# A change to a kernel

A Trainium2 kernel in Tile for eight cores. Each change is traced through the code before it is run; then its result is given, and at the end why.

## The inputs

From the reference program:

~~~python
kernel_name = 'mk_adj_resnorm_d4_adj_r2_861291'
~~~

The reference program's inputs, by name, type and shape, before any split over the cores:

~~~text
x: bfloat16 [8, 1024, 128]
adj: bfloat16 [8, 1024, 1024]
L0_gnn_weight: bfloat16 [256, 128]
L0_gnn_bias: bfloat16 [128]
L1_gnn_w_se: bfloat16 [3, 128]
L1_gnn_b_se: bfloat16 [3]
L1_gnn_conv1_w: bfloat16 [128, 128, 1]
L1_gnn_bn1_g: bfloat16 [128]
L1_gnn_bn1_b: bfloat16 [128]
L1_gnn_bn1_m: bfloat16 [128]
L1_gnn_bn1_v: bfloat16 [128]
L1_gnn_conv2_w: bfloat16 [128, 128, 17]
L1_gnn_bn2_g: bfloat16 [128]
L1_gnn_bn2_b: bfloat16 [128]
L1_gnn_bn2_m: bfloat16 [128]
L1_gnn_bn2_v: bfloat16 [128]
L1_gnn_w_msg: bfloat16 [128, 128]
L1_gnn_b_msg: bfloat16 [128]
L1_gnn_w_ih: bfloat16 [384, 256]
L1_gnn_b_ih: bfloat16 [384]
L1_gnn_w_hh: bfloat16 [384, 128]
L1_gnn_b_hh: bfloat16 [384]
L2_gnn_W_proj: bfloat16 [128, 128]
L2_gnn_a_w: bfloat16 [1, 65]
L2_gnn_bias: bfloat16 [128]
L3_gnn_W: bfloat16 [128, 128]
L3_gnn_conv_w: bfloat16 [4]
L3_gnn_conv_b: bfloat16 [1]
~~~

## The kernel

This version passes the check below. Lines that stand in the diff are not repeated here, as marked.

~~~python
import concourse.tile as tile
from concourse import bass, mybir
from concourse.masks import make_identity
F32 = mybir.dt.float32
BF = mybir.dt.bfloat16
ALU = mybir.AluOpType
ACT = mybir.ActivationFunctionType
LN_EPS = 1e-5
T = 8
P = 128
N = 1024
def input_shard_spec():
    graph = ("core_a", "core_b", "hbm")
    return {"x": (graph, None, None), "adj": (graph, None, None)}
def kernel(tc: tile.TileContext, ins: dict, outs: list) -> None:
    nc = tc.nc
    with (
        tc.sbuf_pool(name="sb", bufs=1) as sb,
        tc.sbuf_pool(name="wk", bufs=3) as wk,
        tc.psum_pool(name="pbig", bufs=3) as pbig,
        tc.psum_pool(name="pacc", bufs=2) as pacc,
        nc.allow_non_contiguous_dma(reason="small weight vectors"),
    ):
        build(nc, tc, ins, outs, sb, wk, pbig, pacc)
# ... lines 25 to 64 stand in the diff
    nc.sync.dma_start(out=wmsg[:], in_=ins["L1_gnn_w_msg"])
    wih = sb.tile([P, 3, 256], BF, name="wih")
    nc.sync.dma_start(out=wih[:], in_=ins["L1_gnn_w_ih"].rearrange("(a p) k -> p a k", p=P))
    whh = sb.tile([P, 3, P], BF, name="whh")
    nc.sync.dma_start(out=whh[:], in_=ins["L1_gnn_w_hh"].rearrange("(a p) k -> p a k", p=P))
    wproj = sb.tile([P, P], BF, name="wproj")
# ... lines 71 to 159 stand in the diff
        [whh[:, a, :] for a in range(3)] + [wproj[:], w3[:]]
    for i, s_ in enumerate(srcs):
        PE.transpose(pb[:, blk(i)], s_, ident[:])
    wT = sb.tile([P, 13, P], BF, name="wT")
# ... lines 164 to 201 stand in the diff
    V.tensor_scalar(out=sel[:, 0:18].rearrange("p (a b) -> p a b", b=3), in0=i3.broadcast_to([3, 6, 3]),
                    scalar1=-2.0, scalar2=None, op0=ALU.mult)
    for c, n in ((32, 6), (64, 3), (105, 3)):
        V.tensor_copy(out=sel[:, c:c + 3 * n].rearrange("p (a b) -> p a b", b=3), in_=i3.broadcast_to([3, n, 3]))
    crow = sb.tile([1, 3, P], BF, name="crow")
    G.memset(crow[:], 0.0)
    for k, c, n in ((0, 6, 6), (0, 15, 3), (0, 35, 3), (0, 41, 6), (0, 67, 6), (0, 108, 6),
                    (1, 15, 3), (1, 44, 3), (1, 70, 3), (1, 111, 3)):
        G.memset(crow[:, k, c:c + n], -1.0)
    G.memset(crow[:, 2, 73:82], 1.0)
# ... lines 212 to 219 stand in the diff
    V.tensor_copy(out=wrep[:], in_=ps[:, 128:256])
    perm = sb.tile([P, P], BF, name="perm")
# ... lines 222 to 415 stand in the diff
~~~

## The check

Each version is built for the chip and then run in the instruction-level simulator with its race detector on. The run must end, and the outputs must be finite and agree with the reference within bounds. A version can fail by a data race, a semaphore race, a deadlock, NaN or inf, wrong values, a read of memory that it has not written, or a refusal by the build. The simulator fills memory that was never written with NaN and refuses most reads of bytes that still belong to an earlier tile. Tile gives a tile its slot at its first write; tiles of one tag take their slots in the order in which the code first writes them, while other ready work may be reordered; a deadlock over slots is found when the kernel is built.

## Change 1, to the kernel above

~~~diff
--- before.py
+++ after.py
@@ -25,40 +25,53 @@
 def build(nc, tc, ins, outs, sb, wk, pbig, pacc):
     ins = {k: v[:] for k, v in ins.items()}
     V, S, G, PE = nc.vector, nc.scalar, nc.gpsimd, nc.tensor
+    order = {mybir.EngineType.PE, mybir.EngineType.Activation, mybir.EngineType.DVE, mybir.EngineType.Pool,
+             mybir.EngineType.SP}
+    mine = sb.tile([P, T, P], BF, name="mine")
+    with tc.manual_schedule(engines=order):
+        compute(nc, tc, ins, sb, wk, pbig, pacc, mine)
+    every = sb.tile([P, 8, T, P], BF, name="every")
+    with tc.collective(replica_groups=[list(range(8))], shared_outs=[every[:]], sems=1) as cc:
+        (recv,) = cc.sems
+        cc.remote_dma_broadcast_einops(every[:], mine[:], remote_sem=recv, repeat="R p t f -> S p R t f")
+        cc.wait_inc(recv, 16, acquire=[every[:]])
+    for r in range(8):
+        nc.sync.dma_start(out=outs[0][r].rearrange("(p t) d -> p t d", t=T), in_=every[:, r])
+def compute(nc, tc, ins, sb, wk, pbig, pacc, mine):
+    V, S, G, PE = nc.vector, nc.scalar, nc.gpsimd, nc.tensor
     def big():
         return pbig.tile([P, 1024], F32, name="big")
     def acc():
         return pacc.tile([P, 512], F32, name="acc")
     def blk(i):
         return slice(i * P, (i + 1) * P)
+    def half(k):
+        return slice(512 * k, 512 * k + 512)
+    def mm(o, l, r, start=True, stop=True):
+        PE.matmul(o, l, r, start=start, stop=stop, skip_group_check=not start)
+    ident = sb.tile([P, P], BF, name="ident")
+    make_identity(nc, ident[:])
     xs = sb.tile([P, T, P], BF, name="xs")
     adj = [sb.tile([P, N], BF, name=f"adj{t}") for t in range(T)]
-    nc.scalar.dma_start(out=xs[:], in_=ins["x"][0].rearrange("(t p) d -> p t d", p=P))
+    adjv = ins["adj"][0].rearrange("(p t) m -> t p m", t=T)
     w0 = sb.tile([P, 2, P], BF, name="w0")
+    nc.scalar.dma_start(out=xs[:], in_=ins["x"][0].rearrange("(p t) d -> p t d", t=T))
     nc.scalar.dma_start(out=w0[:], in_=ins["L0_gnn_weight"].rearrange("(a p) f -> p a f", p=P))
     for t in range(T):
-        nc.sync.dma_start(out=adj[t][:], in_=ins["adj"][0, t * P:(t + 1) * P, :])
-    vrows = sb.tile([8, P], BF, name="vrows")
-    for i, nm in enumerate(["bn1_g", "bn2_g", "bn1_v", "bn2_v", "bn1_m", "bn2_m", "bn1_b", "bn2_b"]):
-        nc.gpsimd.dma_start(out=vrows[i:i + 1, :], in_=ins["L1_gnn_" + nm].unsqueeze(0))
-    b0 = sb.tile([P, 2, 129], BF, name="b0")
+        nc.sync.dma_start(out=adj[t][:], in_=adjv[t])
+    b0 = sb.tile([P, 129], BF, name="b0")
     G.memset(b0[:], 0.0)
-    for j in range(2):
-        nc.scalar.dma_start(out=b0[0:1, j, 0:P], in_=ins["L0_gnn_bias"].unsqueeze(0))
-    bg = sb.tile([P, 512], BF, name="bg")
-    G.memset(bg[:], 0.0)
-    nc.scalar.dma_start(out=bg[0:1, 0:384], in_=ins["L1_gnn_b_ih"].unsqueeze(0))
-    nc.scalar.dma_start(out=bg[1:2, 0:256], in_=ins["L1_gnn_b_hh"][0:256].unsqueeze(0))
-    nc.scalar.dma_start(out=bg[1:2, 384:512], in_=ins["L1_gnn_b_hh"][256:384].unsqueeze(0))
-    bm = sb.tile([P, P], BF, name="bm")
-    G.memset(bm[:], 0.0)
-    nc.scalar.dma_start(out=bm[0:1, :], in_=ins["L1_gnn_b_msg"].unsqueeze(0))
+    nc.gpsimd.dma_start(out=b0[0:1, 0:P], in_=ins["L0_gnn_bias"].unsqueeze(0))
     ones = sb.tile([P, P], BF, name="ones")
     G.memset(ones[:], 1.0)
+    mhalf = sb.tile([P, T], F32, name="mhalf")
+    G.memset(mhalf[:], -0.5)
+    xw = sb.tile([P, T, 129], BF, name="xw")
+    G.memset(xw[:, :, 128:129], 1.0)
+    conv2 = sb.tile([P, P, 17], BF, name="conv2")
+    nc.sync.dma_start(out=conv2[:], in_=ins["L1_gnn_conv2_w"])
     conv1 = sb.tile([P, P], BF, name="conv1")
     nc.sync.dma_start(out=conv1[:], in_=ins["L1_gnn_conv1_w"].rearrange("o i k -> o (i k)"))
-    conv2 = sb.tile([P, P, 17], BF, name="conv2")
-    nc.sync.dma_start(out=conv2[:], in_=ins["L1_gnn_conv2_w"])
     wse = sb.tile([3, P], BF, name="wse")
     nc.sync.dma_start(out=wse[:], in_=ins["L1_gnn_w_se"])
     wmsg = sb.tile([P, P], BF, name="wmsg")
@@ -71,89 +84,109 @@
     nc.sync.dma_start(out=wproj[:], in_=ins["L2_gnn_W_proj"])
     w3 = sb.tile([P, P], BF, name="w3")
     nc.sync.dma_start(out=w3[:], in_=ins["L3_gnn_W"])
+    vrows = sb.tile([8, P], BF, name="vrows")
+    for i, nm in enumerate(["bn1_g", "bn2_g", "bn1_v", "bn2_v", "bn1_m", "bn2_m", "bn1_b", "bn2_b"]):
+        nc.gpsimd.dma_start(out=vrows[i:i + 1, :], in_=ins["L1_gnn_" + nm].unsqueeze(0))
     awc = sb.tile([P, 3], BF, name="awc")
     aw = ins["L2_gnn_a_w"]
+    nc.gpsimd.dma_start(out=awc[:, 2:3], in_=aw[0:1, 64:65].to_broadcast([P, 1]))
     for h in range(4):
         nc.gpsimd.dma_start(out=awc[32 * h:32 * h + 32, 0:2], in_=aw[0, 0:64].rearrange("(k d) -> d k", d=32))
-    nc.gpsimd.dma_start(out=awc[:, 2:3], in_=aw[0:1, 64:65].to_broadcast([P, 1]))
+    bm = sb.tile([P, P], BF, name="bm")
+    G.memset(bm[:], 0.0)
+    nc.gpsimd.dma_start(out=bm[0:1, :], in_=ins["L1_gnn_b_msg"].unsqueeze(0))
+    bg = sb.tile([P, 512], BF, name="bg")
+    G.memset(bg[:], 0.0)
+    nc.gpsimd.dma_start(out=bg[0:1, 0:384], in_=ins["L1_gnn_b_ih"].unsqueeze(0))
+    nc.gpsimd.dma_start(out=bg[1:2, 0:256], in_=ins["L1_gnn_b_hh"][0:256].unsqueeze(0))
+    nc.gpsimd.dma_start(out=bg[1:2, 384:512], in_=ins["L1_gnn_b_hh"][256:384].unsqueeze(0))
     cw = sb.tile([P, 5], BF, name="cw")
     nc.gpsimd.dma_start(out=cw[:, 0:4], in_=ins["L3_gnn_conv_w"].unsqueeze(0).to_broadcast([P, 4]))
     nc.gpsimd.dma_start(out=cw[:, 4:5], in_=ins["L3_gnn_conv_b"].unsqueeze(0).to_broadcast([P, 1]))
     b2 = sb.tile([P, P], BF, name="b2")
     nc.gpsimd.dma_start(out=b2[:], in_=ins["L2_gnn_bias"].unsqueeze(0).to_broadcast([P, P]))
-    ident = sb.tile([P, P], BF, name="ident")
-    make_identity(nc, ident[:])
-    mhalf = sb.tile([P, T], F32, name="mhalf")
-    G.memset(mhalf[:], -0.5)
-    wcol = sb.tile([P, 2], F32, name="wcol")
-    V.tensor_copy(out=wcol[:, 0:1], in_=awc[:, 2:3])
-    V.tensor_scalar(out=wcol[:, 1:2], in0=awc[:, 2:3], scalar1=0.2, scalar2=None, op0=ALU.mult)
-    cwf = sb.tile([P, 5], F32, name="cwf")
-    V.tensor_copy(out=cwf[:], in_=cw[:])
-    def rstd(dst, var_ap, eps, n):
-        tmp = wk.tile([P, n], F32, name=f"rs{n}")
-        V.tensor_scalar(out=tmp[:], in0=var_ap, scalar1=eps, scalar2=None, op0=ALU.add)
-        G.tensor_tensor(out=dst, in0=tmp[:], in1=mhalf[:, 0:n], op=ALU.pow)
+    def ln_tail(y, outs_, eps, st):
+        k = len(outs_)
+        mv = wk.tile([P, k, 2], F32, name=f"mv{k}")
+        rs = wk.tile([P, k], F32, name=f"rs{k}")
+        nb = wk.tile([P, k], F32, name=f"nb{k}")
+        for i in range(k):
+            V.bn_aggr(out=mv[:, i, :], in_=st[:, i])
+        G.tensor_scalar(out=rs[:], in0=mv[:, :, 1], scalar1=1.0, scalar2=eps, op0=ALU.mult, op1=ALU.add)
+        G.tensor_tensor(out=rs[:], in0=rs[:], in1=mhalf[:, 0:k], op=ALU.pow)
+        G.tensor_tensor(out=nb[:], in0=mv[:, :, 0], in1=rs[:], op=ALU.mult)
+        G.tensor_scalar(out=nb[:], in0=nb[:], scalar1=-1.0, scalar2=0.0, op0=ALU.mult, op1=ALU.add)
+        for i in range(k):
+            G.tensor_scalar(out=outs_[i], in0=y[:, i, :], scalar1=rs[:, i:i + 1], scalar2=nb[:, i:i + 1],
+                            op0=ALU.mult, op1=ALU.add)
     def layernorm(y, outs_, eps):
         k = len(outs_)
         st = wk.tile([P, k, 6], F32, name=f"st{k}")
-        mv = wk.tile([P, k, 2], F32, name=f"mv{k}")
-        rs = wk.tile([P, k], F32, name=f"rsd{k}")
         for i in range(k):
             V.bn_stats(out=st[:, i, :], in_=y[:, i, :])
-            V.bn_aggr(out=mv[:, i, :], in_=st[:, i, :])
-        rstd(rs[:], mv[:, :, 1], eps, k)
-        for i in range(k):
-            V.tensor_scalar(out=outs_[i], in0=y[:, i, :], scalar1=mv[:, i, 0:1], scalar2=rs[:, i:i + 1],
-                            op0=ALU.subtract, op1=ALU.mult)
-    def transpose_blocks(src, dst):
-        ps = big()
-        pb = ps[:].bitcast(BF)
-        for t in range(T):
-            PE.transpose(pb[:, blk(t)], src[:, t, :], ident[:])
-        V.tensor_copy(out=dst[:, 0:512], in_=pb[:, 0:512])
-        S.copy(out=dst[:, 512:1024], in_=pb[:, 512:1024])
+        ln_tail(y, outs_, eps, st)
     xT = sb.tile([P, N], BF, name="xT")
-    transpose_blocks(xs, xT)
-    xw = sb.tile([P, T, 129], BF, name="xw")
-    G.memset(xw[:, :, 128:129], 1.0)
-    ps = big()
+    ps = big()
+    pb = ps[:].bitcast(BF)
     for t in range(T):
-        PE.matmul(ps[:, blk(t)], xT[:, blk(t)], w0[:, 1, :], start=True, stop=True)
-    V.tensor_copy(out=xw[:, 0:4, 0:P], in_=ps[:, 0:512].rearrange("p (t f) -> p t f", f=P))
-    S.copy(out=xw[:, 4:8, 0:P], in_=ps[:, 512:1024].rearrange("p (t f) -> p t f", f=P))
+        PE.transpose(pb[:, blk(t)], xs[:, t, :], ident[:])
+    V.tensor_copy(out=xT[:, half(0)], in_=pb[:, half(0)])
+    S.copy(out=xT[:, half(1)], in_=pb[:, half(1)])
+    ps = big()
+    for t in range(T):
+        mm(ps[:, blk(t)], xT[:, blk(t)], w0[:, 1, :])
+    V.tensor_copy(out=xw[:, 0:4, 0:P], in_=ps[:, half(0)].rearrange("p (t f) -> p t f", f=P))
+    S.copy(out=xw[:, 4:8, 0:P], in_=ps[:, half(1)].rearrange("p (t f) -> p t f", f=P))
     AT = sb.tile([P, T, N], BF, name="AT")
     x1 = sb.tile([P, T, P], BF, name="x1")
     rinv = sb.tile([P, T], F32, name="rinv")
-    E1 = [sb.tile([P, N], BF, name=f"E1_{t}") for t in range(T)]
-    csum = sb.tile([P, T], F32, name="csum")
-    for tp in range(T // 2):
-        ps = big()
-        pb = ps[:].bitcast(BF).rearrange("p (t m n) -> p t m n", t=2, m=T)
-        for k in range(2):
-            t = 2 * tp + k
-            for m in range(T):
-                PE.transpose(pb[:, k, m, :], adj[t][:, blk(m)], ident[:])
-            if k == 0:
-                V.tensor_copy(out=AT[:, :, blk(t)], in_=pb[:, k])
-            else:
-                S.copy(out=AT[:, :, blk(t)], in_=pb[:, k])
-        a = acc()
-        PE.matmul(a[:, 0:258], ones[:], b0[:].rearrange("p a b -> p (a b)"), start=True, stop=True)
-        for k in range(2):
-            t = 2 * tp + k
-            PE.matmul(a[:, 129 * k:129 * k + 128], xT[:, blk(t)], w0[:, 0, :], start=False, stop=True,
-                      skip_group_check=True)
-            for m in range(T):
-                PE.matmul(a[:, 129 * k:129 * k + 129], AT[:, m, blk(t)], xw[:, m, :], start=False,
-                          stop=(m == T - 1), skip_group_check=True)
-        av = a[:, 0:258].rearrange("p (k f) -> p k f", k=2)
+    def a_trans(t):
+        ps = acc()
+        pb = ps[:].bitcast(BF).rearrange("p (m n) -> p m n", m=T)
+        src = adj[t][:].rearrange("p (q m) -> p m q", m=T)
+        for m in range(T):
+            PE.transpose(pb[:, m, :], src[:, m, :], ident[:])
+        (V.tensor_copy if t % 2 == 0 else S.copy)(out=AT[:, :, blk(t)], in_=pb)
+    l0 = {}
+    def l0_mm(t):
+        tp, k = divmod(t, 2)
+        if k == 0:
+            l0[tp] = big()
+        o = l0[tp][:, 512 * k:512 * k + 129]
+        mm(o, ones[:], b0[:])
+        PE.matmul(o[:, 0:P], xT[:, blk(t)], w0[:, 0, :], start=False, stop=True, skip_group_check=True)
+        for m in range(T):
+            mm(o, AT[:, m, blk(t)], xw[:, m, :], start=False)
+    def l0_ew(tp):
+        av = l0[tp][:].rearrange("p (k f) -> p k f", k=2)
         y = wk.tile([P, 2, P], F32, name="y")
         V.scalar_tensor_tensor(out=y[:], in0=av[:, :, 0:P], scalar=0.0, in1=xs[:, 2 * tp:2 * tp + 2, :],
                                op0=ALU.max, op1=ALU.add)
         V.tensor_scalar(out=rinv[:, 2 * tp:2 * tp + 2], in0=av[:, :, P], scalar1=1e-9, scalar2=None, op0=ALU.add)
         layernorm(y, [x1[:, 2 * tp, :], x1[:, 2 * tp + 1, :]], LN_EPS)
+    for t in range(T):
+        a_trans(t)
+        if t >= 1:
+            l0_mm(t - 1)
+        if t >= 2 and t % 2 == 0:
+            l0_ew(t // 2 - 1)
+    l0_mm(T - 1)
+    l0_ew(3)
     V.reciprocal(out=rinv[:], in_=rinv[:])
+    ps = acc()
+    pb = ps[:].bitcast(BF)
+    PE.transpose(pb[:, 0:8], vrows[:], ident[0:8, 0:8])
+    bnc = sb.tile([P, 8], F32, name="bnc")
+    V.tensor_copy(out=bnc[:], in_=pb[:, 0:8])
+    bsc = sb.tile([P, 2], F32, name="bsc")
+    bsh = sb.tile([P, 2], F32, name="bsh")
+    G.tensor_scalar(out=bsc[:], in0=bnc[:, 2:4], scalar1=1.0, scalar2=1e-5, op0=ALU.mult, op1=ALU.add)
+    G.tensor_tensor(out=bsc[:], in0=bsc[:], in1=mhalf[:, 0:2], op=ALU.pow)
+    G.tensor_tensor(out=bsc[:], in0=bsc[:], in1=bnc[:, 0:2], op=ALU.mult)
+    G.tensor_tensor(out=bsh[:], in0=bsc[:], in1=bnc[:, 4:6], op=ALU.mult)
+    G.tensor_tensor(out=bsh[:], in0=bnc[:, 6:8], in1=bsh[:], op=ALU.subtract)
+    c2s = sb.tile([P, P, 17], BF, name="c2s")
+    G.tensor_scalar(out=c2s[:], in0=conv2[:], scalar1=bsc[:, 1:2], scalar2=1.0, op0=ALU.mult, op1=ALU.mult)
     ps = big()
     pb = ps[:].bitcast(BF)
     srcs = [conv1[:], wmsg[:]] + [wih[:, a, 128 * k:128 * k + 128] for k in range(2) for a in range(3)] + \
@@ -164,38 +197,6 @@
     V.tensor_copy(out=wT[:], in_=pb[:, 0:13 * P].rearrange("p (a f) -> p a f", f=P))
     wcv1, wmsT, wi0, wi1, wh, w3T = (wT[:, 0, :], wT[:, 1, :], wT[:, 2:5, :], wT[:, 5:8, :], wT[:, 8:11, :],
                                      wT[:, 12, :])
-    ps = acc()
-    pb = ps[:].bitcast(BF)
-    PE.transpose(pb[:, 0:8], vrows[:], ident[0:8, 0:8])
-    bnc = sb.tile([P, 8], F32, name="bnc")
-    V.tensor_copy(out=bnc[:], in_=pb[:, 0:8])
-    bsc = sb.tile([P, 2], F32, name="bsc")
-    rstd(bsc[:], bnc[:, 2:4], 1e-5, 2)
-    V.tensor_tensor(out=bsc[:], in0=bsc[:], in1=bnc[:, 0:2], op=ALU.mult)
-    bsh = sb.tile([P, 2], F32, name="bsh")
-    V.tensor_tensor(out=bsh[:], in0=bsc[:], in1=bnc[:, 4:6], op=ALU.mult)
-    V.tensor_tensor(out=bsh[:], in0=bnc[:, 6:8], in1=bsh[:], op=ALU.subtract)
-    c2s = sb.tile([P, P, 17], BF, name="c2s")
-    V.tensor_scalar(out=c2s[:], in0=conv2[:], scalar1=bsc[:, 1:2], scalar2=None, op0=ALU.mult)
-    c2T = sb.tile([P, 17, P], BF, name="c2T")
-    for lo, hi in ((0, 8), (8, 16), (16, 17)):
-        ps = big()
-        pb = ps[:].bitcast(BF)
-        for k in range(lo, hi):
-            PE.transpose(pb[:, blk(k - lo)], c2s[:, :, k], ident[:])
-        eng = V.tensor_copy if lo != 8 else S.copy
-        eng(out=c2T[:, lo:hi, :], in_=pb[:, 0:(hi - lo) * P].rearrange("p (a f) -> p a f", f=P))
-    WV = sb.tile([P, 136], BF, name="WV")
-    V.tensor_copy(out=WV[:, 0:P], in_=wT[:, 11, :])
-    BD = sb.tile([P, 8], BF, name="BD")
-    G.memset(BD[:], 0.0)
-    for h in range(4):
-        hs = slice(32 * h, 32 * h + 32)
-        V.tensor_copy(out=BD[hs, h:h + 1], in_=awc[hs, 0:1])
-        V.tensor_copy(out=BD[hs, 4 + h:5 + h], in_=awc[hs, 1:2])
-    ps = acc()
-    PE.matmul(ps[:, 0:8], wproj[:], BD[:], start=True, stop=True)
-    V.tensor_copy(out=WV[:, P:136], in_=ps[:, 0:8])
     sel = sb.tile([3, P], BF, name="sel")
     G.memset(sel[:], 0.0)
     i3 = ident[0:3, 0:3].unsqueeze(1)
@@ -212,8 +213,8 @@
     G.memset(crow[:, 2, 96:105], 1.0)
     ps = acc()
     for k in range(3):
-        PE.matmul(ps[:, k:k + 1], crow[:, k, :], ones[0:1, 0:1], start=True, stop=True)
-    PE.matmul(ps[:, 128:256], wse[:], sel[:], start=True, stop=True)
+        mm(ps[:, k:k + 1], crow[:, k, :], ones[0:1, 0:1])
+    mm(ps[:, 128:256], wse[:], sel[:])
     lev = sb.tile([P, 3], F32, name="lev")
     V.tensor_copy(out=lev[:], in_=ps[:, 0:3])
     wrep = sb.tile([P, P], BF, name="wrep")
@@ -222,194 +223,306 @@
     G.memset(perm[:], 0.0)
     V.tensor_copy(out=perm[:, 0:32], in_=ident[:, 32:64])
     V.tensor_copy(out=perm[:, 64:96], in_=ident[:, 96:128])
+    wcol = sb.tile([P, 2], F32, name="wcol")
+    V.tensor_copy(out=wcol[:, 0:1], in_=awc[:, 2:3])
+    V.tensor_scalar(out=wcol[:, 1:2], in0=awc[:, 2:3], scalar1=0.2, scalar2=None, op0=ALU.mult)
+    cwf = sb.tile([P, 5], F32, name="cwf")
+    V.tensor_copy(out=cwf[:], in_=cw[:])
+    E1 = [sb.tile([P, N], BF, name=f"E1_{t}") for t in range(T)]
+    E2 = [sb.tile([P, N], BF, name=f"E2_{t}") for t in range(T)]
+    exps, masks = [], []
+    for dst, srcf, col in ((E1, lambda t: adj[t][:], 0), (E2, lambda t: AT[:, t, :], 1)):
+        for t in range(T):
+            def e(dst=dst, srcf=srcf, col=col, t=t):
+                S.activation(out=dst[t][:], in_=srcf(t), func=ACT.Exp, scale=wcol[:, col:col + 1])
+            def m_(dst=dst, srcf=srcf, t=t):
+                V.scalar_tensor_tensor(out=dst[t][:], in0=srcf(t), scalar=1e-5, in1=dst[t][:], op0=ALU.is_gt,
+                                       op1=ALU.mult)
+            exps.append(e)
+            masks.append(m_)
+    def do_exps(n):
+        for _ in range(min(n, len(exps))):
+            exps.pop(0)()
+    def do_masks(n):
+        for _ in range(min(n, len(masks))):
+            if len(exps) >= len(masks):
+                exps.pop(0)()
+            masks.pop(0)()
+    c2T = sb.tile([P, 17, P], BF, name="c2T")
+    do_exps(3)
+    do_masks(2)
+    def taps(lo, hi, copy):
+        ps = big()
+        pb = ps[:].bitcast(BF)
+        for k in range(lo, hi):
+            PE.transpose(pb[:, blk(k - lo)], c2s[:, :, k], ident[:])
+        copy(out=c2T[:, lo:hi, :], in_=pb[:, 0:(hi - lo) * P].rearrange("p (a f) -> p a f", f=P))
     x1T = sb.tile([P, N], BF, name="x1T")
-    transpose_blocks(x1, x1T)
+    ps = big()
+    pb = ps[:].bitcast(BF)
+    for t in range(T):
+        PE.transpose(pb[:, blk(t)], x1[:, t, :], ident[:])
+    V.tensor_copy(out=x1T[:, half(0)], in_=pb[:, half(0)])
+    S.copy(out=x1T[:, half(1)], in_=pb[:, half(1)])
+    taps(0, 9, V.tensor_copy)
+    taps(9, 17, S.copy)
     h1 = sb.tile([P, N + 16], BF, name="h1")
     G.memset(h1[:, 0:8], 0.0)
     G.memset(h1[:, N + 8:N + 16], 0.0)
+    h1v = h1[:, 8:N + 8].rearrange("c (p t) -> c t p", t=T)
     ps = big()
     for k in range(2):
-        PE.matmul(ps[:, 512 * k:512 * k + 512], wcv1, x1T[:, 512 * k:512 * k + 512], start=True, stop=True)
-        S.activation(out=h1[:, 8 + 512 * k:520 + 512 * k], in_=ps[:, 512 * k:512 * k + 512], func=ACT.Relu,
-                     bias=bsh[:, 0:1], scale=bsc[:, 0:1])
+        mm(ps[:, half(k)], wcv1, x1T[:, half(k)])
+    S.activation(out=h1v, in_=ps[:].rearrange("c (t p) -> c t p", t=T), func=ACT.Relu, bias=bsh[:, 0:1],
+                 scale=bsc[:, 0:1])
     ps = big()
     for k in range(2):
-        PE.matmul(ps[:, 512 * k:512 * k + 512], wrep[:], x1T[:, 512 * k:512 * k + 512], start=True, stop=True)
-    s32 = sb.tile([P, N], F32, name="s32")
+        mm(ps[:, half(k)], wrep[:], x1T[:, half(k)])
+    s32 = sb.tile([P, N], F32, name="s32", tag="f32a")
     S.copy(out=s32[0:64, :], in_=ps[0:64, :])
     S.activation(out=s32[64:128, :], in_=ps[64:128, :], func=ACT.Square, bias=lev[64:128, 2:3])
     sH = sb.tile([P, N], BF, name="sH")
+    dL = sb.tile([P, N], BF, name="dL")
+    dR = sb.tile([P, N], BF, name="dR")
     V.tensor_copy(out=sH[:], in_=s32[:])
     V.scalar_tensor_tensor(out=s32[:], in0=sH[:], scalar=lev[:, 0:1], in1=s32[:], op0=ALU.mult, op1=ALU.add)
     V.tensor_copy(out=sH[:], in_=s32[:])
-    dL = sb.tile([P, N], BF, name="dL")
     V.scalar_tensor_tensor(out=dL[:], in0=sH[:], scalar=lev[:, 1:2], in1=s32[:], op0=ALU.mult, op1=ALU.add)
-    dR = sb.tile([P, N], BF, name="dR")
-    ps = big()
-    for k in range(2):
-        PE.matmul(ps[:, 512 * k:512 * k + 512], perm[:], dL[:, 512 * k:512 * k + 512], start=True, stop=True)
-    S.copy(out=dR[:], in_=ps[:])
     msg = sb.tile([P, T, P], BF, name="msg")
     for k in range(2):
         ps = acc()
-        PE.matmul(ps[:], ones[:], bm[:].unsqueeze(1).broadcast_to([P, 4, P]), start=True, stop=True)
+        mm(ps[:], ones[:], bm[:].unsqueeze(1).broadcast_to([P, 4, P]))
         for t in range(4):
-            PE.matmul(ps[:, blk(t)], x1T[:, blk(4 * k + t)], wmsT, start=False, stop=True, skip_group_check=True)
+            mm(ps[:, blk(t)], x1T[:, blk(4 * k + t)], wmsT, start=False)
         S.activation(out=msg[:, 4 * k:4 * k + 4, :], in_=ps[:].rearrange("p (t d) -> p t d", t=4), func=ACT.Relu)
     xcT = sb.tile([P, N], BF, name="xcT")
+    x1q = x1T[:].rearrange("c (t p) -> c p t", t=T)
     ps = big()
     for k in range(2):
-        o = ps[:, 512 * k:512 * k + 512]
+        o = ps[:, half(k)]
         for j in range(17):
             PE.matmul(o, c2T[:, j, :], h1[:, 512 * k + j:512 * k + j + 512], start=(j == 0), stop=False)
-        PE.matmul(o, ident[:], x1T[:, 512 * k:512 * k + 512], start=False, stop=True)
-        S.activation(out=xcT[:, 512 * k:512 * k + 512], in_=o, func=ACT.Relu, bias=bsh[:, 1:2])
+        PE.matmul(o, ident[:], x1q[:, 64 * k:64 * k + 64, :], start=False, stop=True)
+        if k == 0:
+            ps2 = big()
+            for kk in range(2):
+                mm(ps2[:, half(kk)], perm[:], dL[:, half(kk)])
+            do_exps(3)
+            S.copy(out=dR[:], in_=ps2[:])
+            do_exps(3)
+            do_masks(4)
+        S.activation(out=xcT[:].rearrange("c (t p) -> c p t", t=T)[:, 64 * k:64 * k + 64, :],
+                     in_=o.rearrange("c (p t) -> c p t", t=T), func=ACT.Relu, bias=bsh[:, 1:2])
     nmT = sb.tile([P, N], BF, name="nmT")
     ag = [acc(), acc()]
-    for m in range(T):
+    kms = {}
+    def dist(m):
         ps = big()
         for k in range(2):
-            PE.matmul(ps[:, 512 * k:512 * k + 512], dL[:, blk(m)], dR[:, 512 * k:512 * k + 512], start=True, stop=True)
+            mm(ps[:, half(k)], dL[:, blk(m)], dR[:, half(k)])
         km = wk.tile([P, N], BF, name="km")
         S.activation(out=km[:], in_=ps[:], func=ACT.Exp, scale=-1.0)
         V.tensor_tensor(out=km[:], in0=km[:], in1=AT[:, m, :], op=ALU.mult)
-        for k in range(2):
-            PE.matmul(ag[k][:], msg[:, m, :], km[:, 512 * k:512 * k + 512], start=(m == 0), stop=(m == T - 1))
-    for k in range(2):
-        V.tensor_copy(out=nmT[:, 512 * k:512 * k + 512], in_=ag[k][:])
+        kms[m] = km
+    def nmp(m):
+        for k in range(2):
+            PE.matmul(ag[k][:], msg[:, m, :], kms[m][:, half(k)], start=(m == 0), stop=(m == T - 1))
+    for m in range(T):
+        dist(m)
+        if m >= 2:
+            nmp(m - 2)
+        if m % 2 == 1:
+            do_masks(1)
+    nmp(T - 2)
+    nmp(T - 1)
+    V.tensor_copy(out=nmT[:, half(0)], in_=ag[0][:])
+    S.copy(out=nmT[:, half(1)], in_=ag[1][:])
     x2 = sb.tile([P, T, P], BF, name="x2")
-    for tp in range(T // 2):
+    x2T = sb.tile([P, N], BF, name="x2T")
+    gp, gr, gn = {}, {}, {}
+    def gate_mm(tp):
         ps = big()
         for k in range(2):
             t = 2 * tp + k
-            o = ps[:, 512 * k:512 * k + 512]
-            PE.matmul(o, ones[:], bg[:], start=True, stop=True)
-            PE.matmul(o[:, 0:256], x1T[:, blk(t)], wh[:, 0:2, :], start=False, stop=True, skip_group_check=True)
-            PE.matmul(o[:, 384:512], x1T[:, blk(t)], wh[:, 2, :], start=False, stop=True, skip_group_check=True)
-            PE.matmul(o[:, 0:384], xcT[:, blk(t)], wi0, start=False, stop=True, skip_group_check=True)
-            PE.matmul(o[:, 0:384], nmT[:, blk(t)], wi1, start=False, stop=True, skip_group_check=True)
-        pv = ps[:].rearrange("p (k f) -> p k f", k=2)
+            o = ps[:, half(k)]
+            mm(o, ones[:], bg[:])
+            mm(o[:, 0:256], x1T[:, blk(t)], wh[:, 0:2, :], start=False)
+            mm(o[:, 384:512], x1T[:, blk(t)], wh[:, 2, :], start=False)
+            mm(o[:, 0:384], xcT[:, blk(t)], wi0, start=False)
+            mm(o[:, 0:384], nmT[:, blk(t)], wi1, start=False)
+        gp[tp] = ps[:].rearrange("p (k f) -> p k f", k=2)
+        gr[tp] = wk.tile([P, 2, 256], BF, name="rz")
+        S.activation(out=gr[tp][:], in_=gp[tp][:, :, 0:256], func=ACT.Tanh, scale=0.5)
+    def gate_n(tp):
+        ga = wk.tile([P, 2, P], F32, name="ga")
+        V.scalar_tensor_tensor(out=ga[:], in0=gr[tp][:, :, 0:P], scalar=1.0, in1=gp[tp][:, :, 384:512], op0=ALU.add,
+                               op1=ALU.mult)
+        V.scalar_tensor_tensor(out=ga[:], in0=ga[:], scalar=0.5, in1=gp[tp][:, :, 256:384], op0=ALU.mult, op1=ALU.add)
+        gn[tp] = wk.tile([P, 2, P], BF, name="nn")
+        S.activation(out=gn[tp][:], in_=ga[:], func=ACT.Tanh)
+    def gate_out(tp):
+        nn = gn[tp]
         xx = x1[:, 2 * tp:2 * tp + 2, :]
-        rz = wk.tile([P, 2, 256], BF, name="rz")
-        S.activation(out=rz[:], in_=pv[:, :, 0:256], func=ACT.Tanh, scale=0.5)
-        ga = wk.tile([P, 2, P], F32, name="ga")
-        V.scalar_tensor_tensor(out=ga[:], in0=rz[:, :, 0:P], scalar=1.0, in1=pv[:, :, 384:512], op0=ALU.add, op1=ALU.mult)
-        V.scalar_tensor_tensor(out=ga[:], in0=ga[:], scalar=0.5, in1=pv[:, :, 256:384], op0=ALU.mult, op1=ALU.add)
-        nn = wk.tile([P, 2, P], BF, name="nn")
-        S.activation(out=nn[:], in_=ga[:], func=ACT.Tanh)
         V.tensor_tensor(out=nn[:], in0=xx, in1=nn[:], op=ALU.subtract)
-        V.scalar_tensor_tensor(out=nn[:], in0=rz[:, :, P:256], scalar=-1.0, in1=nn[:], op0=ALU.add, op1=ALU.mult)
+        V.scalar_tensor_tensor(out=nn[:], in0=gr[tp][:, :, P:256], scalar=-1.0, in1=nn[:], op0=ALU.add, op1=ALU.mult)
         y = wk.tile([P, 2, P], F32, name="y")
         V.scalar_tensor_tensor(out=y[:], in0=xx, scalar=4.0, in1=nn[:], op0=ALU.mult, op1=ALU.add)
         layernorm(y, [x2[:, 2 * tp, :], x2[:, 2 * tp + 1, :]], 4 * LN_EPS)
-    E2 = [sb.tile([P, N], BF, name=f"E2_{t}") for t in range(T)]
-    for t in range(T):
-        S.activation(out=E1[t][:], in_=adj[t][:], func=ACT.Exp, scale=wcol[:, 0:1])
-        V.scalar_tensor_tensor(out=E1[t][:], in0=adj[t][:], scalar=1e-5, in1=E1[t][:], op0=ALU.is_gt, op1=ALU.mult,
-                               accum_out=csum[:, t:t + 1])
-        S.activation(out=E2[t][:], in_=AT[:, t, :], func=ACT.Exp, scale=wcol[:, 1:2])
-        V.scalar_tensor_tensor(out=E2[t][:], in0=AT[:, t, :], scalar=1e-5, in1=E2[t][:], op0=ALU.is_gt, op1=ALU.mult)
-    x2T = sb.tile([P, N], BF, name="x2T")
-    transpose_blocks(x2, x2T)
+    WV = sb.tile([P, 136], BF, name="WV")
+    BD = sb.tile([P, 8], BF, name="BD")
+    G.memset(BD[:], 0.0)
+    for h in range(4):
+        hs = slice(32 * h, 32 * h + 32)
+        V.tensor_copy(out=BD[hs, h:h + 1], in_=awc[hs, 0:1])
+        V.tensor_copy(out=BD[hs, 4 + h:5 + h], in_=awc[hs, 1:2])
     uf = sb.tile([P, T, 4], F32, name="uf")
     rf = sb.tile([P, T, 4], F32, name="rf")
+    qf = sb.tile([P, T, 4], F32, name="qf")
     hq = sb.tile([P, T, 4, 33], BF, name="hq")
-    qf = sb.tile([P, T, 4], F32, name="qf")
     du = sb.tile([P, T, 4, P], BF, name="du")
-    for tp in range(T // 2):
+    x2b = sb.tile([P, T, P], F32, name="x2b", tag="f32b")
+    def proj(tp):
+        ts_ = slice(2 * tp, 2 * tp + 2)
         ps = acc()
-        for k in range(2):
-            PE.matmul(ps[:, 136 * k:136 * k + 136], x2T[:, blk(2 * tp + k)], WV[:], start=True, stop=True)
+        pb = ps[:].bitcast(BF)
+        for k in range(2):
+            PE.transpose(pb[:, blk(k)], x2[:, 2 * tp + k, :], ident[:])
+        cols = slice(256 * tp, 256 * tp + 256)
+        S.copy(out=x2T[:, cols], in_=pb[:, 0:256])
+        ps = acc()
+        for k in range(2):
+            mm(ps[:, 136 * k:136 * k + 136], x2T[:, blk(2 * tp + k)], WV[:])
         pv = ps[:, 0:272].rearrange("p (k f) -> p k f", k=2)
-        ts_ = slice(2 * tp, 2 * tp + 2)
         S.activation(out=uf[:, ts_, :], in_=pv[:, :, 128:132], func=ACT.Exp, scale=0.8)
         S.activation(out=rf[:, ts_, :], in_=pv[:, :, 132:136], func=ACT.Exp, scale=0.8)
         S.activation(out=qf[:, ts_, :], in_=pv[:, :, 132:136], func=ACT.Exp, scale=0.2)
         for k in range(2):
             t = 2 * tp + k
+            V.tensor_scalar(out=du[:, t, 0, :], in0=ident[:], scalar1=uf[:, t, 0:1], scalar2=None, op0=ALU.mult)
             V.tensor_tensor(out=hq[:, t, :, 0:32], in0=pv[:, k, 0:128].rearrange("p (h d) -> p h d", h=4),
                             in1=qf[:, t, :].unsqueeze(2).broadcast_to([P, 4, 32]), op=ALU.mult)
-            V.tensor_copy(out=hq[:, t, :, 32], in_=qf[:, t, :])
-    for h in range(4):
+        V.tensor_copy(out=hq[:, ts_, :, 32], in_=qf[:, ts_, :])
+    ps = acc()
+    mm(ps[:, 0:8], wproj[:], BD[:])
+    V.tensor_copy(out=WV[:, 0:P], in_=wT[:, 11, :])
+    V.tensor_copy(out=WV[:, P:136], in_=ps[:, 0:8])
+    for tp in range(4):
+        gate_mm(tp)
+        do_exps(2)
+        gate_n(tp)
+        if tp >= 1:
+            gate_out(tp - 1)
+        if tp >= 2:
+            proj(tp - 2)
+    gate_out(3)
+    do_masks(2)
+    proj(2)
+    do_masks(2)
+    proj(3)
+    do_exps(16)
+    do_masks(16)
+    for h in range(1, 4):
         for t in range(T):
             G.tensor_scalar(out=du[:, t, h, :], in0=ident[:], scalar1=uf[:, t, h:h + 1], scalar2=1.0, op0=ALU.mult,
                             op1=ALU.mult)
-    agg = sb.tile([P, T, 4, 32], F32, name="agg")
-    for h in range(4):
-        a = acc()
-        av = a[:, 0:264].rearrange("p (t d) -> p t d", t=T)
-        for j in range(T):
-            ps = big()
-            for i in range(T):
-                PE.matmul(ps[:, blk(i)], E1[i][:, blk(j)], du[:, i, h, :], start=True, stop=True)
-            R = wk.tile([P, N], BF, name="R")
-            if j % 4 == 3:
-                V.scalar_tensor_tensor(out=R[:], in0=ps[:], scalar=rf[:, j, h:h + 1], in1=E2[j][:], op0=ALU.mult,
-                                       op1=ALU.max)
-            else:
-                S.activation(out=R[:], in_=ps[:], func=ACT.Copy, scale=rf[:, j, h:h + 1])
-                V.tensor_tensor(out=R[:], in0=R[:], in1=E2[j][:], op=ALU.max)
-            for i in range(T):
-                PE.matmul(av[:, i, :], R[:, blk(i)], hq[:, j, h, :], start=(j == 0 and i == 0), stop=(j == T - 1),
-                          skip_group_check=True)
-        den = wk.tile([P, T], F32, name="den")
-        V.reciprocal(out=den[:], in_=av[:, :, 32])
-        V.tensor_tensor(out=agg[:, :, h, :], in0=av[:, :, 0:32], in1=den[:].unsqueeze(2).broadcast_to([P, T, 32]),
-                        op=ALU.mult)
+    G.tensor_tensor(out=x2b[:], in0=x2[:], in1=b2[:].unsqueeze(1).broadcast_to([P, T, P]), op=ALU.add)
+    y3 = sb.tile([P, T, P], F32, name="y3", tag="f32a")
+    st3 = sb.tile([P, T, 4, 6], F32, name="st3")
+    aggs, Rs = {}, {}
+    units = [(h, j) for h in range(4) for j in range(T)]
+    def att(u):
+        h, j = units[u]
+        ps = big()
+        for i in range(T):
+            mm(ps[:, blk(i)], E1[i][:].rearrange("p (q m) -> p m q", m=T)[:, j, :], du[:, i, h, :])
+        R = wk.tile([P, N], BF, name="R")
+        if u % 6 == 5:
+            V.scalar_tensor_tensor(out=R[:], in0=ps[:], scalar=rf[:, j, h:h + 1], in1=E2[j][:], op0=ALU.mult,
+                                   op1=ALU.max)
+        else:
+            S.activation(out=R[:], in_=ps[:], func=ACT.Copy, scale=rf[:, j, h:h + 1])
+            V.tensor_tensor(out=R[:], in0=R[:], in1=E2[j][:], op=ALU.max)
+        Rs[u] = R
+    def att_agg(u):
+        h, j = units[u]
+        if j == 0:
+            aggs[h] = acc()
+        av = aggs[h][:, 0:264].rearrange("p (t d) -> p t d", t=T)
+        for i in range(T):
+            PE.matmul(av[:, i, :], Rs[u][:, blk(i)], hq[:, j, h, :], start=(j == 0 and i == 0), stop=(j == T - 1),
+                      skip_group_check=True)
+        if j == T - 1:
+            hs = slice(32 * h, 32 * h + 32)
+            den = wk.tile([P, T], F32, name="den")
+            z = wk.tile([P, T, 32], F32, name="z")
+            V.reciprocal(out=den[:], in_=av[:, :, 32])
+            V.tensor_tensor(out=z[:], in0=av[:, :, 0:32], in1=den[:].unsqueeze(2).broadcast_to([P, T, 32]),
+                            op=ALU.mult)
+            E_ = V if h == 3 else G
+            E_.tensor_tensor(out=z[:], in0=z[:], in1=x2b[:, :, hs], op=ALU.add)
+            V.scalar_tensor_tensor(out=z[:], in0=z[:], scalar=0.5, in1=z[:], op0=ALU.mult, op1=ALU.max)
+            E_.tensor_tensor(out=y3[:, :, hs], in0=z[:], in1=x2[:, :, hs], op=ALU.add)
+            for t in range(T):
+                V.bn_stats(out=st3[:, t, h, :], in_=y3[:, t, hs])
+    for u in range(32):
+        att(u)
+        if u >= 2:
+            att_agg(u - 2)
+    att_agg(30)
+    att_agg(31)
     x3 = sb.tile([P, T, P], BF, name="x3")
-    for tp in range(T // 2):
+    x3T = sb.tile([P, N], BF, name="x3T")
+    h3 = sb.tile([P, T, P], F32, name="h3", tag="f32b")
+    c = sb.tile([P, T, P], BF, name="c3")
+    for tp in range(4):
         ts_ = slice(2 * tp, 2 * tp + 2)
-        z = wk.tile([P, 2, P], F32, name="z")
-        V.tensor_tensor(out=z[:], in0=agg[:, ts_].rearrange("p t h d -> p t (h d)"), in1=x2[:, ts_, :], op=ALU.add)
-        V.tensor_tensor(out=z[:], in0=z[:], in1=b2[:].unsqueeze(1).broadcast_to([P, 2, P]), op=ALU.add)
-        V.scalar_tensor_tensor(out=z[:], in0=z[:], scalar=0.5, in1=z[:], op0=ALU.mult, op1=ALU.max)
-        y = wk.tile([P, 2, P], F32, name="y")
-        V.tensor_tensor(out=y[:], in0=z[:], in1=x2[:, ts_, :], op=ALU.add)
-        layernorm(y, [x3[:, 2 * tp, :], x3[:, 2 * tp + 1, :]], LN_EPS)
-    x3T = sb.tile([P, N], BF, name="x3T")
-    transpose_blocks(x3, x3T)
-    h3 = sb.tile([P, T, P], F32, name="h3")
-    c = sb.tile([P, T, P], BF, name="c3")
-    ps = big()
-    for t in range(T):
-        PE.matmul(ps[:, blk(t)], x3T[:, blk(t)], w3T, start=True, stop=True)
-    pv = ps[:].rearrange("p (t f) -> p t f", t=T)
-    S.copy(out=h3[:], in_=pv)
-    V.tensor_scalar(out=c[:], in0=pv, scalar1=cwf[:, 3:4], scalar2=None, op0=ALU.mult)
-    mine = sb.tile([P, T, P], BF, name="mine")
+        ln_tail(y3[:, ts_, :], [x3[:, 2 * tp, :], x3[:, 2 * tp + 1, :]], LN_EPS, st3[:, ts_])
+    for tp in range(4):
+        ts_ = slice(2 * tp, 2 * tp + 2)
+        ps = acc()
+        pb = ps[:].bitcast(BF)
+        for k in range(2):
+            PE.transpose(pb[:, blk(k)], x3[:, 2 * tp + k, :], ident[:])
+        cols = slice(256 * tp, 256 * tp + 256)
+        V.tensor_copy(out=x3T[:, cols], in_=pb[:, 0:256])
+        ps = acc()
+        for k in range(2):
+            mm(ps[:, blk(k)], x3T[:, blk(2 * tp + k)], w3T)
+        pv = ps[:, 0:256].rearrange("p (t f) -> p t f", t=2)
+        V.tensor_scalar(out=c[:, ts_, :], in0=pv, scalar1=cwf[:, 3:4], scalar2=None, op0=ALU.mult)
+        S.copy(out=h3[:, ts_, :], in_=pv)
     for step in (2, 1, 0):
         hk = sb.tile([P, T, P], F32, name=f"hk{step}")
-        if step:
-            V.tensor_scalar(out=hk[:], in0=h3[:], scalar1=cwf[:, step:step + 1], scalar2=None, op0=ALU.mult)
-        else:
-            V.tensor_scalar(out=hk[:], in0=h3[:], scalar1=cwf[:, 0:1], scalar2=cwf[:, 4:5], op0=ALU.mult, op1=ALU.add)
-        cn = sb.tile([P, T, P], BF, name=f"c_{step}")
-        for tp in range(T // 2):
-            ts_ = slice(2 * tp, 2 * tp + 2)
+        s2 = cwf[:, 4:5] if step == 0 else 0.0
+        cn = sb.tile([P, T, P], BF, name=f"c_{step}") if step else None
+        for g in range(2):
+            gs = slice(4 * g, 4 * g + 4)
+            G.tensor_scalar(out=hk[:, gs, :], in0=h3[:, gs, :], scalar1=cwf[:, step:step + 1], scalar2=s2, op0=ALU.mult,
+                            op1=ALU.add)
             a = acc()
-            for k in range(2):
+            if step:
                 for m in range(T):
-                    PE.matmul(a[:, blk(k)], AT[:, m, blk(2 * tp + k)], c[:, m, :], start=(m == 0), stop=(m == T - 1))
-            if step:
-                for k in range(2):
-                    t = 2 * tp + k
+                    for k in range(4):
+                        PE.matmul(a[:, blk(k)], AT[:, m, blk(4 * g + k)], c[:, m, :], start=(m == 0 and k == 0),
+                                  stop=(m == T - 1), skip_group_check=True)
+                for k in range(4):
+                    t = 4 * g + k
                     V.scalar_tensor_tensor(out=cn[:, t, :], in0=a[:, blk(k)], scalar=rinv[:, t:t + 1], in1=hk[:, t, :],
                                            op0=ALU.mult, op1=ALU.add)
-            else:
-                z = wk.tile([P, 2, P], F32, name="z")
+                continue
+            for k in range(4):
+                for m in range(T):
+                    PE.matmul(a[:, blk(k)], AT[:, m, blk(4 * g + k)], c[:, m, :], start=(m == 0 and k == 0),
+                              stop=(m == T - 1), skip_group_check=True)
+            for k2 in range(2):
+                ts_ = slice(4 * g + 2 * k2, 4 * g + 2 * k2 + 2)
+                z = wk.tile([P, 2, P], F32, name="z2")
                 for k in range(2):
-                    t = 2 * tp + k
-                    V.scalar_tensor_tensor(out=z[:, k, :], in0=a[:, blk(k)], scalar=rinv[:, t:t + 1], in1=hk[:, t, :],
-                                           op0=ALU.mult, op1=ALU.add)
+                    t = 4 * g + 2 * k2 + k
+                    V.scalar_tensor_tensor(out=z[:, k, :], in0=a[:, blk(2 * k2 + k)], scalar=rinv[:, t:t + 1],
+                                           in1=hk[:, t, :], op0=ALU.mult, op1=ALU.add)
                 V.scalar_tensor_tensor(out=z[:], in0=z[:], scalar=0.2, in1=z[:], op0=ALU.mult, op1=ALU.max)
                 y = wk.tile([P, 2, P], F32, name="y")
                 V.tensor_tensor(out=y[:], in0=z[:], in1=x3[:, ts_, :], op=ALU.add)
-                layernorm(y, [mine[:, 2 * tp, :], mine[:, 2 * tp + 1, :]], LN_EPS)
+                layernorm(y, [mine[:, t, :] for t in range(ts_.start, ts_.stop)], LN_EPS)
         c = cn
-    every = sb.tile([P, 8, T, P], BF, name="every")
-    with tc.collective(replica_groups=[list(range(8))], shared_outs=[every[:]], sems=1) as cc:
-        (recv,) = cc.sems
-        cc.remote_dma_broadcast_einops(every[:], mine[:], remote_sem=recv, repeat="R p t f -> S p R t f")
-        cc.wait_inc(recv, 16, acquire=[every[:]])
-    for r in range(8):
-        nc.sync.dma_start(out=outs[0][r].rearrange("(t p) d -> p t d", p=P), in_=every[:, r])
~~~

### Trace

1. Hunks in diff order.
   - `build`/`compute`: `mine` is allocated first, compute runs under `tc.manual_schedule(engines=order)` for five engines, and the collective with `recv` moves ahead of the definition of `compute`.
   - Loads: token layout becomes `(p t)`, `b0` shrinks to [P,129], and small loads move to the GpSimd queue.
   - Helpers: `ln_tail` runs on GpSimd after its `V.bn_aggr`; `rstd` and `transpose_blocks` go.
   - Layer 0: `a_trans` takes an `acc` bank, `l0_mm` a `big`.
   - Batch-norm constants and `c2s` move earlier, to GpSimd.
   - `E1`/`E2` come from queued closures; taps split 9 and 8; `h1`, `xcT` are written permuted.
   - `dist`/`nmp`, the gates, `proj` and `att`/`att_agg` are staggered. Tags `f32a`, `f32b` are shared.
   - Final propagation uses four blocks per `acc`; output is stored `(p t)`.

2. Does the new layout agree everywhere? `xs[p,t]` is token 8p+t, and `adj[t][p,c]` is row 8p+t, column c. In `a_trans`, `src[:, m, :]` takes columns 8q+m, so `AT[q, m, 128t+p]` = adj[8p+t, 8q+m]. For t=0, m=0 it pairs row 8p with column 8q; for t=7, m=7, row 8p+7 with 8q+7. The contraction over (q,m) meets `xw[:, m, :]`, whose row q is token 8q+m. The store `"(p t) d -> p t d"` undoes the layout. Consistent.

3. Does the convolution still see neighbouring tokens? `h1v = h1[:, 8:N + 8].rearrange("c (p t) -> c t p", t=T)` puts PSUM column 128t+p at position 8p+t, so taps slide over natural order; both 8-column pads are zeroed. The residual takes `x1q[:, 64 * k:64 * k + 64, :]`, that is p 0..63 with all t, natural tokens 0..511 for k=0 and 512..1023 for k=1. `xcT` is written through the inverse view. The moving operand is 64×8 = 512 elements against 512 outputs. The line `xcT[:].rearrange("c (t p) -> c p t", t=T)` closes this.

4. Attention order: `E1[i]` viewed `"p (q m) -> p m q"` at j gives adj[8p+i, 8q+j]. Multiplying by the diagonal `du[:, i, h, :]` yields ps[q, 128i+p]; `E2[j]` is from `AT[:, j, :]`, index [q, 128i+p]. The two match for j=0, j=3 and j=7.

5. Are every exp and mask issued, exp first? Counts remaining (exps, masks): 16,16; after `do_exps(3)`, `do_masks(2)`: 13,14. In the convolution, 7 and 10. Across `dist` at m=1,3,5,7 the masks go 9,8,7, and at 7 against 7 the guard pops one exp, giving 6,6. Gates take the exps 4,2,0,0. Masks then go 4, 2 and 0 under `do_masks(16)`. The guard `if len(exps) >= len(masks)` holds exp before mask at each pop. `wcol` is written before the first exp, and `AT` is complete since layer 0. Defaults bind `srcf`, `col`, `t`.

6. PSUM capacity: `pbig` 3×2 banks and `pacc` 2×1, eight in all. Can fixed program order deadlock on a slot? That needs a tile's first write before the last use of the tile `bufs` earlier.
   - `l0[0]` is written at t=1, read by `l0_ew(0)` at t=2; `l0[1]` starts at t=3. No more than one or two are live.
   - Convolution: `ps` and `ps2` occupy two slots; both are read before `dist(0)`.
   - `ag` takes both `acc` slots at `nmp(0)`; no other `acc` is written until the copies into `nmT`.
   - `gp[tp]` is finished in `gate_n(tp)`.
   - `aggs[1]` starts at `att_agg(8)`, after `att_agg(7)` has read `aggs[0]`.
   No cycle in PSUM.

7. The same for `wk`, three slots. `km` of m=3 needs `kms[0]` gone; `nmp(0)` is issued in iteration 2. `R` of u=3 needs `Rs[0]` gone; `att_agg(0)` is at u=2. The last, u=31, needs `Rs[28]`, used at u=30. `rz` of tp=3 needs `gr[0]`, finished in `gate_out(0)` at tp=1. `nn` is the same. Closed by `att_agg(u - 2)` and `nmp(m - 2)` coming before `att(u + 1)` and `dist(m + 1)`.

8. One-slot tags: `f32a` holds `s32`, last read when `dL` is made, then `y3`, first written in `att_agg(7)`. `f32b` holds `x2b`, last read in `att_agg(31)`, then `h3`, first written by `S.copy` after it. Neither old tile is touched later.

9. Accumulation bits. Layer 0: each half of `big` is its own bank, opened by `mm(o, ones[:], b0[:])`; later matmuls have start False. In the last stage `start=(m == 0 and k == 0)` clears the whole bank once. For step 2, k=1, m=0 lands on clear bits and overwrites; k=3, m=7 adds. The Trainium skill's PSUM page says a matmul without `first_mm` overwrites where clear and adds where set, and that a first flag only on the bank's first matmul is sound for disjoint columns. Blocks are disjoint columns. Step 0, k outer, behaves alike.

10. Taps 0..8 write nine blocks of 256 bytes: 2304 of 4096 bytes. Block 8 starts at byte 2048, a bank edge, so no output straddles. `a_trans` fills exactly 2048 bytes. PE transpose blocks are even and aligned.

11. Operand legality. GpSimd must not touch PSUM: `ln_tail` reads `y`, `mv`, `rs`; `c2s` reads `conv2`; `hk` reads `h3`; all SBUF. Batch-norm values pass through `V.tensor_copy(out=bnc[:], in_=pb[:, 0:8])`. VectorE two-tensor ops pair PSUM with SBUF: `gr` with `gp`, `pv` with `qf`. Scalars in `ln_tail` are both F32.

12. Layer norm algebra: `nb` = -mean·rs, output y·rs+nb. For `x3`, `st3[:, t, h, :]` has four equal chunks of 32, and `st[:, i]` is [P,4,6], aggregated. `bn_stats` for each h follows the write of `y3[:, :, hs]`, so all chunks exist before `ln_tail`.

13. Space, SBUF, 32-byte rounding. Up to `b2` with `mine` and `every`: 50,080. `xT`, `AT`, `x1`, small ones, `c2s`, `wT`, selectors: 80,000. `E1`, `E2`: 112,768. `c2T` to `nmT` with `f32a`: 137,632. `x2` to `st3` with `f32b`: 157,600. `x3`, `x3T`, `c3`, three `hk`, two `c_`: 180,128. One `wk` round: `y`, `rz`, `ga`, `z`, `z2` at 1024, `km` and `R` at 2048, `nn` 512, small ones 192, total 9,920; by three, 29,760. Sum 209,888 against about 208 KiB. It fits by about 2,900 bytes.

14. New names before first read: `mhalf`, `xw` column 128, `ident` are written at the top; `WV` before `proj(0)`; `du` h=0 in `proj`, h=1..3 before `att(0)`; `hk` before its use. `cn` is None only at step 0, where it is never written. The collective still waits `cc.wait_inc(recv, 16, acquire=[every[:]])` before the stores.

15. Weighing: no step left a fault. The riskiest new access is the reuse of three `R` slots and two `acc` slots under fixed order, closed by `att_agg(u - 2)` following `att(u)` and coming before `att(u + 1)`. The remaining doubt is the thin SBUF margin. The forecast is a pass.

Verdict before the run: it passes the check (chance of passing: 86 in 100).

### Result

The version passed the check.

## Why change 1 passed

A near version read memory that it had not written, or went out of bounds:

~~~text
concourse.bass_interp.WorkerFailure: Worker process crashed during simulation: 1 (exit code 1), 2 (exit code 1), 3 (exit code 1), 4 (exit code 1), 5 (exit code 1), 6 (exit code 1), 7 (exit code 1), 8 (exit code 1)
Worker 1 raised RuntimeError: Attempt to read data for sbuf tensor E2_1_522 (id: 81) accessed memory that's uninitialized
(The other workers' errors are in this exception's `raised`, and on stderr.)
~~~

From that version to this one:

~~~diff
--- before.py
+++ after.py
@@ -246,4 +246,6 @@
     def do_masks(n):
         for _ in range(min(n, len(masks))):
+            if len(exps) >= len(masks):
+                exps.pop(0)()
             masks.pop(0)()
     c2T = sb.tile([P, 17, P], BF, name="c2T")
~~~

The place most easily broken is the pairing of each queued exp with its mask. Each mask closure reads `in1=dst[t][:]` and writes the same tile, so the exp that first fills the tile must be issued earlier. Both lists hold 16 closures, E1 first and then E2, and are drained at separate places.

The counts (exps, masks) left are 13 and 14 after `do_exps(3)` and `do_masks(2)`, then 7 and 10 after the convolution. `do_masks(1)` at m = 1, 3 and 5 leaves 7 and 7. At m = 7 the tenth mask is due, for `E2[1]`, but only nine exps have been issued. `if len(exps) >= len(masks):` fires there, its only time, and issues the tenth exp, leaving 6 and 6. Later the exps run ahead again: the gates empty that list before the last six masks.

The near version lacks those two lines. Its tenth mask is traced before any write of `E2[1]`, and the message names `E2_1_522` as uninitialized. Tile orders accesses from the traced sequence, so it could not supply a write that came later in the code. The rule, that a first write must be traced before the first read, comes from the code and the message. A chip was not run.

The trace in hindsight. Step 5 decided it: it reached "7 against 7" at m = 7 and found that the guard pops one exp there, exactly the tile the near run lost. Step 15 ranked the `R` and `acc` slots as riskiest instead; those also hold. Step 13's sum recounts to 209,888 bytes, about 2,900 below the limit of about 208 KiB, and the build settles that doubt. The pass also settles the slot order of steps 6 and 7, when the kernel is built.

To carry over. When producers and consumers are queued as closures and drained in separate batches, count both lists at every drain and check that each consumer's producer is already issued, above all where the two counts become equal.
